# A change to a kernel

A Trainium2 kernel in raw Bass. Each change is traced through the code before it is run; then its result is given, and at the end why.

## The inputs

From the reference program:

~~~python
kernel_name = 'mk_flamingo_gated_d1_seqx_r8_f01f62'
~~~

The reference program's inputs, by name, type and shape:

~~~text
x: float32 [4, 256, 256]
fside_BxS2xS2_0: float32 [4, 256, 256]
ctx_1024: float32 [4, 256, 128]
g_xattn: float32 [1]
g_ffn: float32 [1]
L0_ffn_expert_wealth: float32 [8]
L0_ffn_conf_W: float32 [8, 256]
L0_ffn_conf_b: float32 [8]
L0_ffn_base_gate: float32 [256, 896]
L0_ffn_base_up: float32 [256, 896]
L0_ffn_base_down: float32 [896, 256]
L0_ffn_gate_A: float32 [8, 256, 64]
L0_ffn_gate_B: float32 [8, 64, 896]
L0_ffn_up_A: float32 [8, 256, 64]
L0_ffn_up_B: float32 [8, 64, 896]
L0_ffn_down_A: float32 [8, 896, 64]
L0_ffn_down_B: float32 [8, 64, 256]
~~~

## The kernel

This version passes the check below. Parts that the changes do not touch are left out, as marked.

~~~python
from contextlib import ExitStack
import concourse.bass as bass
from concourse import mybir
ALU = mybir.AluOpType
ACT = mybir.ActivationFunctionType
F32 = mybir.dt.float32
F32R = mybir.dt.float32r
I32 = mybir.dt.int32
U32 = mybir.dt.uint32
BF16 = mybir.dt.bfloat16
AX_X = mybir.AxisListType.X
P = 128
# ... lines 13 to 19 left out
    return (pairs + groups * (P - 1)) // P
def products_of(m):
    def split_product(outs, hi, lo, whi, wlo, first, last):
        n = len(outs)
        for i in range(n):
            m.matmul(outs[i], hi, whi[i], start=first, stop=False, skip_group_check=True)
        for i in range(n):
            m.matmul(outs[i], hi, wlo[i], start=False, stop=False, skip_group_check=True)
        for i in range(n):
            ins = m.matmul(outs[i], lo, whi[i], start=False, stop=last, skip_group_check=True)
        return ins
    return split_product
def build(nc, x, fside, ctxw, g_xattn, g_ffn, wealth, conf_W, conf_b,
          base_gate, base_up, base_down, gate_A, gate_B, up_A, up_B, down_A, down_B, xn, gun, yg, out):
    NB, S, H = x.shape
    I2 = ctxw.shape[2]
    E, _, R = gate_A.shape
    I = base_gate.shape[1]
    ER = E * R
    SCALING = 16.0 / 64.0
    TB = S // P
    NT = NB * TB
    HC, EC, IC = H // P, ER // P, I // P
    IH = I // 2
    K = 2
    NG = K * NT
    PAIRS = NG * P
    G = E // GE
    GR = GE * R
    PT = pair_tiles(PAIRS, G)
    assert yg.shape[0] == PAIRS + PT * P and GR == P and NG * P == 2 * NB * S
    assert PT % 2 == 1
    assert TB == 2 and HC == 2 and I2 == P and ER == 512 and IH <= 512 and fside.shape[1] == S
    stack = ExitStack()
    with stack:
        def sem(name):
            return stack.enter_context(nc.semaphore(name))
        def sb(name, shape, dt=F32, scope=stack):
            return scope.enter_context(nc.sbuf_tensor(name, shape, dt))
        def ps(name, shape, dt=F32, scope=stack):
            return scope.enter_context(nc.psum_tensor(name, shape, dt))
        xs_all = sb("x_resid", [P, NT, H])
        ident = sb("ident", [P, P])
        identb = sb("identb", [P, P], BF16)
        stage1 = ExitStack()
        with stage1:
            q1 = sb("q1", [P, 4, NB, H], F32, stage1)
            q2 = sb("q2", [P, NB, 4, I2], F32, stage1)
            confT = sb("confT", [E, NB, S], F32, stage1)
        WBu_hi = sb("WBu_hi", [P, G, I], F32R)
        WBu_lo = sb("WBu_lo", [P, G, I], F32R)
        WBg_hi = sb("WBg_hi", [P, G, I], F32R)
        WBg_lo = sb("WBg_lo", [P, G, I], F32R)
        WB_hi, WB_lo = (WBg_hi, WBu_hi), (WBg_lo, WBu_lo)
        WA_hi = sb("WA_hi", [P, HC, 2, G, GR], F32R)
        WA_lo = sb("WA_lo", [P, HC, 2, G, GR], F32R)
        WdA_hi = sb("WdA_hi", [P, IC, G, GR], F32R)
# ... lines 77 to 83 stand in the diff
        tok = sb("tok", [P, PT], I32)
        mask = sb("mask", [P, PT, GE])
        share = sb("share", [P, K, NT])
        warm = sb("warm", [P, 1])
        gates = sb("gates", [P, 2])
        base_scope = ExitStack()
        Wbase_hi = sb("Wbase_hi", [P, 2, HC, I], F32R, base_scope)
        Wbase_lo = sb("Wbase_lo", [P, 2, HC, I], F32R, base_scope)
        part1 = ExitStack()
        with part1:
            def s1(name, shape, dt=F32):
                return sb(name, shape, dt, part1)
            ones = s1("ones", [P, P])
            bst = s1("bst", [P, NT, 6])
            mv = s1("mv", [P, NT, 2])
            rstd = s1("rstd", [P, NT])
            nmr = s1("nmr", [P, NT])
            half = s1("half", [P, 2, HC])
            amx = s1("amx", [P, NB, 2, HC])
            s_rs = s1("s_rs", [P, NB, 2, HC])
            tmp8 = s1("tmp8", [P, NB, HC])
            am1 = s1("am1", [P, NB, 4])
            inv1 = s1("inv1", [P, NB, 4])
            sc1 = s1("sc1", [P, NB, 4])
            amx2 = s1("amx2", [P, NB, 2])
            s_rs2 = s1("s_rs2", [P, NB, 2])
            tmp4 = s1("tmp4", [P, NB])
            am2 = s1("am2", [P, NB, 4])
            inv2 = s1("inv2", [P, NB, 4])
            sc2 = s1("sc2", [P, NB, 4])
            sc2g = s1("sc2g", [P, NB, TB])
            bst2 = s1("bst2", [P, NT, 6])
            mv2 = s1("mv2", [P, NT, 2])
            rstd2 = s1("rstd2", [P, NT])
            nmr2 = s1("nmr2", [P, NT])
            cW = s1("cW", [E, H])
            cWT_hi = s1("cWT_hi", [P, HC, E], F32R)
            cWT_lo = s1("cWT_lo", [P, HC, E], F32R)
            rows = s1("rows", [P, 2, E])
            gin = s1("gin", [P, 2])
            rounder = s1("rounder", [P, 2])
            bids = s1("bids", [P, NT, E])
            eq = s1("eq", [P, NT, E])
            pick = s1("pick", [P, K, NT, E])
            pickb = s1("pickb", [P, NG, G], BF16)
            gp = s1("gp", [P, NG, G])
            par = s1("par", [P, NG])
            before = s1("before", [P, P])
            beforeb = s1("beforeb", [P, P], BF16)
            onesb = s1("onesb", [P, P], BF16)
            place = s1("place", [P, NG, G])
            placef = s1("placef", [P, NG])
            ptile = s1("ptile", [P, NG])
            prow = s1("prow", [P, NG])
            csum = s1("csum", [P, 3, 2 * G])
            tiles_g = s1("tiles_g", [P, G])
            start_g = s1("start_g", [P, G])
# ... lines 141 to 152 left out
            best = s1("best", [P, 2, NT])
            key = s1("key", [P, NT])
            tiebreak = s1("tiebreak", [P, E])
            dif = s1("dif", [P, NT])
            linear = ExitStack()
            with linear:
                qT = sb("qT", [P, NB, 2, HC, S], BF16, linear)
# ... lines 160 to 162 left out
            sb("qT_rows", [P, NB, 2, HC, S], BF16, part1)
            x2T_hi = s1("x2T_hi", [P, NB, HC, S], F32R)
            x2T_lo = s1("x2T_lo", [P, NB, HC, S], F32R)
            brow = s1("brow", [P, 2, 2, I])
        part2 = ExitStack()
        with part2:
# ... lines 169 to 171 left out
            xT_hi = s2("xT_hi", [P, HC, P], F32R)
            xT_lo = s2("xT_lo", [P, HC, P], F32R)
# ... lines 174 to 191 left out
        with part3:
            yr = sb("yr", [P, K, NT, H], F32, part3)
# ... lines 194 to 197 left out
        with psum:
            pG = ps("pG", [P, 2, 512], F32, psum)
            pU = ps("pU", [P, 2, 512], F32, psum)
# ... lines 201 to 206 left out
        d_raw = [sem(f"d_raw{i}") for i in range(RING)]
# ... lines 208 to 219 left out
        s_bg, s_bu, s_bgc, s_buc = sem("s_bg"), sem("s_bu"), sem("s_bgc"), sem("s_buc")
# ... lines 221 to 233 left out
        s_direct = sem("s_direct")
# ... lines 235 to 245 left out
        def view(n):
            return raw[:, n % RING, :]
        def add(moves, hi, lo, width):
            chunks.append((moves, hi, lo, width))
        def add_rows(source, hi, lo):
            for i in range(2):
                cols = slice(i * IH, (i + 1) * IH)
                add([(view(len(chunks))[:, 0:IH], source[:, cols])], hi[:, cols], lo[:, cols], IH)
        for gu, w in enumerate((base_gate, base_up)):
            for c in range(HC):
                add_rows(w[c * P:(c + 1) * P, :], Wbase_hi[:, gu, c, :], Wbase_lo[:, gu, c, :])
        for c in range(HC):
            for gu, w in enumerate((gate_A, up_A)):
                add([(view(len(chunks)).rearrange("p (e r) -> p e r", e=E), w[:, c * P:(c + 1) * P, :].rearrange("e h r -> h e r"))],
                    WA_hi[:, c, gu].rearrange("p g r -> p (g r)"), WA_lo[:, c, gu].rearrange("p g r -> p (g r)"), ER)
# ... lines 261 to 283 left out
        for n in range(NCH):
            landed.append((landed[n - RING] if n >= RING else 0) + 16 * len(chunks[n][0]))
        PRE = NT - 2
        def results(b, k):
            g0 = (k * NT + TB * b) * P
            return yg[g0:g0 + TB * P, :].rearrange("(t p) h -> p t h", p=P)
        def base_bank(t, gu):
            return pU if t >= TB and gu else pG
# ... lines 292 to 303 left out
        def _(sp):
# ... lines 305 to 309 left out
            for n, (moves, _, _, _) in enumerate(chunks):
                if n >= RING:
                    sp.wait_ge(s_wlo, n - RING + 1)
                for dst, src in moves:
                    sp.dma_start(dst, src).then_inc(d_raw[n % RING], 16)
# ... lines 315 to 324 left out
        def _(pool):
# ... lines 326 to 329 left out
            g.affine_select(out=ident[:, :], in_=ident[:, :], compare_op=ALU.not_equal, fill=1.0, base=0,
# ... lines 331 to 335 left out
            g.affine_select(out=before[:, :], in_=before[:, :], compare_op=ALU.is_ge, fill=0.0, base=-1,
# ... lines 337 to 340 left out
            for i, value in enumerate((ROUND, -ROUND)):
                g.memset(rounder[:, i:i + 1], value).then_inc(s_rounder, 1)
            for i, value in enumerate((-0.5, 0.5)):
                g.memset(half[:, i, :], value).then_inc(s_half, 1)
            for e in range(E):
                g.memset(tiebreak[:, e:e + 1], float(E - e)).then_inc(s_tiebreak, 1)
            g.iota(icol[:, :], pattern=[[1, P]], base=0, channel_multiplier=0).then_inc(s_iota, 1)
            g.iota(irow[:, :], pattern=[[1, 1]], base=0, channel_multiplier=1).then_inc(s_iota, 1)
            g.iota(ipad[:, :], pattern=[[P, PT]], base=PAIRS, channel_multiplier=1).then_inc(s_iota, 1)
            def split_lo(n):
                _, hi, lo, width = chunks[n]
                src = raw[:, n % RING, 0:width]
                if n >= CH_1:
                    src = src.rearrange("p (c h) -> p c h", h=H)
                pool.wait_ge(s_whi, n + 1)
                g.tensor_tensor(lo, src, hi, ALU.subtract).then_inc(s_wlo, 1)
            lo_done = [0]
            def lo(count):
                for _ in range(count):
                    split_lo(lo_done[0])
                    lo_done[0] += 1
            def deviations(b, source, made, root, rooted, product, done_):
                ts = slice(TB * b, TB * (b + 1))
                pool.wait_ge(made, b + 1)
                g.tensor_tensor(root[:, ts], source[:, ts, 1], half[:, 0, 0:TB], ALU.pow).then_inc(rooted, 1)
                pool.wait_ge(rooted, b + 1)
                for t in range(TB * b, TB * (b + 1)):
                    ins = g.tensor_scalar(product[:, t:t + 1], source[:, t, 0:1], root[:, t:t + 1], -1.0, ALU.mult, ALU.mult)
                ins.then_inc(done_, 1)
            def deviations1(b):
                deviations(b, mv, s_var, rstd, s_rstd, nmr, s_nmr)
            def deviations2(b):
                deviations(b, mv2, s_var2, rstd2, s_rstd2, nmr2, s_nmr2)
            def roots1(b):
                pool.wait_ge(s_ratio, b + 1)
                g.tensor_tensor(s_rs[:, b], tmp8[:, b, :].unsqueeze(1).to_broadcast([P, 2, HC]), half[:, :, :], ALU.pow).then_inc(s_srs, 1)
            def gated(b):
                pool.wait_ge(s_sg, b + 1)
                hq = dequantised(b)
                g.tensor_tensor(q2[:, b, 0:2, :], hq[:, :, 0:I2], hq[:, :, I2:2 * I2], ALU.mult).then_inc(s_a, 1)
            def roots2(b):
                pool.wait_ge(s_ratio2, b + 1)
                g.tensor_tensor(s_rs2[:, b], tmp4[:, b:b + 1].to_broadcast([P, 2]), half[:, :, 0], ALU.pow).then_inc(s_srs2, 1)
            pool.wait_ge(s_half, 2)
            deviations1(0)
            deviations1(1)
            lo(3)
            roots1(0)
            lo(1)
            deviations1(2)
            roots1(1)
            lo(5)
            roots1(2)
            deviations1(3)
            gated(0)
            lo(1)
            roots2(0)
            lo(1)
            gated(1)
# ... lines 400 to 412 stand in the diff
                if j:
                    pool.wait_ge(s_xT, j)
                g.indirect_dma_start(out=xin[:, :], out_offset=None, in_=xn,
                                     in_offset=bass.IndirectOffsetOnAxis(ap=tok[:, j:j + 1], axis=0)).then_inc(d_xin, 16)
            def gather_base(j):
                if j >= 3:
                    pool.wait_ge(s_gadd, j - 1)
                    pool.wait_ge(s_uadd, j - 1)
                g.indirect_dma_start(out=bin_[:, j % 2].rearrange("p a i -> p (a i)"), out_offset=None, in_=gun,
                                     in_offset=bass.IndirectOffsetOnAxis(ap=tok[:, j:j + 1], axis=0)).then_inc(d_bin[j % 2], 16)
            def scatter(j):
                pool.wait_ge(s_yc, j + 1)
                g.indirect_dma_start(out=yg, out_offset=bass.IndirectOffsetOnAxis(ap=dest[:, j:j + 1], axis=0),
                                     in_=yb[:, :], in_offset=None).then_inc(d_y, 16)
            pool.wait_ge(s_plan, 1)
            pool.wait_ge(d_xn, 16 * NB)
            pool.wait_ge(s_share, 3)
            gather(0)
            gather(1)
            for i in range(2):
                pool.wait_ge(d_bn[i], 16 * NT // 2)
            pool.wait_ge(s_direct, 1)
            gather_base(1)
            gather_base(2)
            for n in range(CH_1, NCH):
                split_lo(n)
            for j in range(1, PT + 3):
                if 2 <= j < PT:
                    gather(j)
                if 3 <= j < PT:
                    gather_base(j)
                if j >= 3:
                    scatter(j - 3)
            for b in range(0, NB, 2):
                pool.wait_ge(s_out1, TB * (b + 1))
                pool.wait_ge(s_second, b // 2 + 1)
                bt = slice(TB * b, TB * (b + 1))
                g.tensor_tensor(xs_all[:, bt, :], xs_all[:, bt, :], yr[:, 1, bt, :], ALU.add).then_inc(s_sum[b], 1)
        @block.scalar
        def _(act):
            a = nc.scalar
            wv = fside.rearrange("b (j p) h -> p b j h", p=P)
            for b in range(NB):
                a.dma_start(q1[:, 2:4, b, :], wv[:, b]).then_inc(d_w[b], 16)
            a.dma_start(cW[:, :], conf_W).then_inc(d_small, 16)
            a.dma_start(rows[:, 0, :], conf_b.rearrange("(a e) -> a e", a=1).to_broadcast([P, E])).then_inc(d_small, 16)
            a.dma_start(rows[:, 1, :], wealth.rearrange("(a e) -> a e", a=1).to_broadcast([P, E])).then_inc(d_small, 16)
            a.dma_start(gin[:, 0:1], g_xattn.rearrange("(a e) -> a e", a=1).to_broadcast([P, 1])).then_inc(d_small, 16)
            a.dma_start(gin[:, 1:2], g_ffn.rearrange("(a e) -> a e", a=1).to_broadcast([P, 1])).then_inc(d_small, 16)
            def split(count, end=CH_1):
                for _ in range(count):
                    if done[0] >= end:
                        break
                    n = done[0]
                    _, hi, _, width = chunks[n]
                    src = raw[:, n % RING, 0:width]
                    if n >= CH_1:
                        src = src.rearrange("p (c h) -> p c h", h=H)
                    if n == CH_U:
                        act.wait_ge(d_xn, 16 * NB)
                        act.wait_ge(s_conf, 1)
                    act.wait_ge(d_raw[n % RING], landed[n])
                    a.copy(hi, src).then_inc(s_whi, 1)
                    done[0] += 1
# ... lines 477 to 509 left out
                a.activation(hq[:, :, 0:I2], hq[:, :, 0:I2], ACT.Silu).then_inc(s_sg, 1)
            def scaled2(b):
                act.wait_ge(s_inv2, b + 1)
                for i in range(4):
                    ins = a.activation(q2[:, b, i, :], q2[:, b, i, :], ACT.Identity, scale=inv2[:, b, i:i + 1], bias=rounder[:, 0:1])
                ins.then_inc(s_t2, 1)
            def integers2(b):
                act.wait_ge(s_t2T, b + 1)
                a.activation(rows_T(b).rearrange("p a s -> p (a s)"), alpha(b)[:, :], ACT.Identity, bias=rounder[:, 1:2]).then_inc(s_q2T, 1)
            def scales_c(b):
                act.wait_ge(s_cbc, b + 1)
                a.copy(row_scales(b), alpha(b)[:, 0:S]).then_inc(s_crow, 1)
            def x2_hi(b):
                act.wait_ge(s_x2Tp, b + 1)
                a.dma_start(xn[b * S:(b + 1) * S, :].rearrange("(t p) h -> p t h", p=P), q1[:, 0:2, b, :]).then_inc(d_xn, 16)
                a.copy(x2T_hi[:, b].rearrange("p c s -> p (c s)"), alpha(b)[:, :]).then_inc(s_x2hi, 1)
            def conf_rows(b):
                act.wait_ge(s_confT, b + 1)
                a.copy(confT[:, b, :], beta(b)[0:E, 0:S]).then_inc(s_confTc, 1)
            def base_out(t):
                for gu in range(2):
                    base_half(t, gu)
                base_store(t)
            def base_half(t, gu):
                made, copied = ((s_bg, s_bgc), (s_bu, s_buc))[gu]
                act.wait_ge(made, t + 1)
                if t >= 2 and gu == 0:
                    act.wait_ge(d_bn[t % 2], 16 * (t // 2))
                a.copy(brow[:, t % 2, gu].rearrange("p (a i) -> p a i", a=2), base_bank(t, gu)[:, :, 0:IH]).then_inc(copied, 1)
            def base_store(t):
                act.wait_ge(s_bgc, t + 1)
                act.wait_ge(s_buc, t + 1)
                a.dma_start(gun[t * P:(t + 1) * P, :], brow[:, t % 2].rearrange("p a i -> p (a i)")).then_inc(d_bn[t % 2], 16)
            act.wait_ge(s_rounder, 2)
            normal1(0)
            split(2)
            normal1(1)
            split(6)
            normal1(2)
            weights_scaled(0)
            rows_scaled(0)
            integers_w(0)
            split(1)
            integers_x(0)
            rows_scaled(1)
            scales_w(0)
            weights_scaled(1)
            integers_x(1)
            silu1(0)
            act.wait_ge(d_small, 80)
            a.activation(gates[:, :], gin[:, :], ACT.Tanh).then_inc(s_gate, 1)
            integers_w(1)
            normal1(3)
            split(2)
            scales_w(1)
            rows_scaled(2)
            weights_scaled(2)
# ... lines 567 to 577 stand in the diff
            integers_w(3)
            silu1(2)
            integers2(1)
# ... lines 581 to 606 stand in the diff
            conf_rows(2)
            x2_hi(3)
            a.activation(warm[:, :], gates[:, 0:1], ACT.Sigmoid).then_inc(s_warm, 1)
# ... lines 610 to 624 stand in the diff
            base_half(5, 0)
# ... lines 626 to 633 stand in the diff
            def x_hi(j):
                act.wait_ge(s_xT, j + 1)
                if not (isinstance(j, int) and j == 0):
                    act.wait_ge(s_A, j)
                if isinstance(j, int) and j == 1:
                    act.wait_ge(s_direct, 1)
                a.copy(xT_hi[:, :, :].rearrange("p c q -> p (c q)"), pX[:, 0:H]).then_inc(s_xhi, 1)
            def xa_hi(j, first=False):
                act.wait_ge(s_xaT, j + 1)
                if not first:
                    act.wait_ge(s_u, j)
                a.copy(xaT_hi[:, :, :].rearrange("p a q -> p (a q)"), pX[:, H:H + 2 * P]).then_inc(s_xahi, 1)
            def group(j):
                src = gid[0:1, j:j + 1] if isinstance(j, int) else gid[0:1, bass.ds(j, 1)]
                return act.value_load(src, min_val=0, max_val=G - 1)
            def down_A_group(j, i, g):
                if isinstance(j, int) and j == 0:
                    act.wait_ge(s_wlo, CH_DA)
                else:
                    act.wait_ge(s_down, j)
                to, w = ((Wd_hi, WdA_hi), (Wd_lo, WdA_lo))[i]
                a.copy(to[:, :, H:H + GR], w[:, :, bass.ds(g, 1), :].rearrange("p c a r -> p c (a r)")).then_inc(s_Wd, 1)
            def silu(j):
                act.wait_ge(s_gadd, j + 1)
                a.activation(gb[:, :], gb[:, :], ACT.Silu).then_inc(s_silu, 1)
            def h_hi(j, first=False):
                act.wait_ge(s_hT, j + 1)
                if not first:
                    act.wait_ge(s_down, j)
                a.copy(hT_hi[:, :, :].rearrange("p c q -> p (c q)"),
                       pT[:, :, :].rearrange("p a q -> p (a q)")[:, 0:I]).then_inc(s_hhi, 1)
            def z_hi(j, first=False):
                act.wait_ge(s_zT, j + 1)
                if not first:
                    act.wait_ge(s_y, j)
                a.copy(zT_hi[:, :], pX[:, 0:P]).then_inc(s_zhi, 1)
            def tile(j, back2=True, back3=True, last=False):
                g = group(j - 1)
                h_hi(j - 1, not back2)
                if back2:
                    z_hi(j - 2, not back3)
                down_A_group(j - 1, 0, g)
                down_A_group(j - 1, 1, g)
                if not last:
                    x_hi(j + 1)
                silu(j)
# ... lines 680 to 687 stand in the diff
            for i in range(2):
                act.wait_ge(d_bn[i], 16 * NT // 2)
            split(NCH - CH_1, NCH)
            silu(0)
            xa_hi(1)
            tile(1, back2=False)
            tile(2, back3=False)
            with act.Fori(3, PT - 1) as j:
                tile(j)
            tile(PT - 1, last=True)
            g = group(PT - 1)
            h_hi(PT - 1)
            z_hi(PT - 2)
            down_A_group(PT - 1, 0, g)
            down_A_group(PT - 1, 1, g)
            z_hi(PT - 1)
            for b in range(0, NB, 2):
                act.wait_ge(d_rows[b][1], 16)
                for t in range(TB * b, TB * (b + 1)):
                    ins = a.activation(yr[:, 1, t, :], yr[:, 1, t, :], ACT.Copy, scale=share[:, 1, t:t + 1])
                ins.then_inc(s_second, 1)
        @block.vector
        def _(dve):
            v = nc.vector
            chains = [0]
            s_chain = sem("s_chain")
            def link(ins):
                ins.then_inc(s_chain, 1)
                chains[0] += 1
                dve.wait_ge(s_chain, chains[0])
            def weights_amax(b):
                dve.wait_ge(s_wT, b + 1)
                v.tensor_reduce(amx[:, b, 1, :], alpha(b)[:, :].rearrange("p (c s) -> p c s", c=HC), AX_X, ALU.max,
                                apply_absolute_value=True).then_inc(s_wamax, 1)
            def context_amax(b):
                dve.wait_ge(s_cT, b + 1)
                v.tensor_reduce(amx2[:, b, 1:2], beta(b)[:, 0:S], AX_X, ALU.max, apply_absolute_value=True).then_inc(s_camax, 1)
            def statistics(b, raw_, out_, made):
                ts = range(TB * b, TB * (b + 1))
                for t in ts:
                    ins = v.bn_stats(raw_[:, t, :], xs_all[:, t, :])
                link(ins)
                for t in ts:
                    ins = v.bn_aggr(out_[:, t, :], raw_[:, t, :])
                link(ins)
                vs = out_[:, TB * b:TB * (b + 1), 1]
                v.tensor_scalar(vs, vs, LN_EPS, None, ALU.add).then_inc(made, 1)
            def stats1(b):
                dve.wait_ge(d_x[b], 16)
                statistics(b, bst, mv, s_var)
            def stats2(b):
                dve.wait_ge(s_x1, b + 1)
                statistics(b, bst2, mv2, s_var2)
            def ratio(of, over, clamped, to, made):
                link(v.tensor_scalar(clamped, clamped, EPS, None, ALU.max))
                link(v.reciprocal(to, over))
                link(v.tensor_tensor(to, of, to, ALU.mult))
                v.tensor_scalar(to, to, EPS * EPS, None, ALU.max).then_inc(made, 1)
            def rows_amax(b):
                dve.wait_ge(s_xT1, b + 1)
                dve.wait_ge(s_wamax, b + 1)
                v.tensor_reduce(amx[:, b, 0, :], alpha(b)[:, :].rearrange("p (c s) -> p c s", c=HC), AX_X, ALU.max,
# ... lines 750 to 806 left out
            def logit_weights():
                dve.wait_ge(s_cWTp, 1)
                pc = beta(0)[:, 0:HC * E].rearrange("p (c e) -> p c e", c=HC)
# ... lines 810 to 860 left out
            def row(r):
                return rows[:, r, :].unsqueeze(1).to_broadcast([P, NT, E])
            def per_tile(ap):
                return ap.unsqueeze(2).to_broadcast([P, NT, E])
            dve.wait_ge(s_conf, 1)
            dve.wait_ge(d_small, 80)
            v.tensor_tensor(bids[:, :, :], A[4][:, 0:NT * E].rearrange("p (t e) -> p t e", t=NT), row(0), ALU.add).then_inc(s_logit, 1)
            dve.wait_ge(s_sig, 1)
            dve.wait_ge(s_tiebreak, E)
            tiebreak_b = tiebreak[:, :].unsqueeze(1).to_broadcast([P, NT, E])
# ... lines 871 to 898 left out
            for i, d in enumerate((1, 2)):
# ... lines 900 to 931 left out
            v.tensor_scalar(tok[:, :], dest[:, :], NT * P - 1, None, ALU.bitwise_and).then_inc(s_plan, 1)
# ... lines 933 to 937 left out
            def x_lo(j):
                dve.wait_ge(s_xhi, j + 1)
                v.tensor_tensor(xT_lo[:, :, :].rearrange("p c q -> p (c q)"), pX[:, 0:H],
                                xT_hi[:, :, :].rearrange("p c q -> p (c q)"), ALU.subtract).then_inc(s_xlo, 1)
# ... lines 942 to 964 left out
            def g_add(j, slot, first=False):
                dve.wait_ge(s_g, j + 1)
                if first:
                    v.tensor_copy(halves(gb[:, :]), pG[:, :, 0:IH]).then_inc(s_gadd, 1)
# ... lines 969 to 971 left out
                v.tensor_tensor(halves(gb[:, :]), pG[:, :, 0:IH], halves(bin_[:, slot, 0, :]), ALU.add).then_inc(s_gadd, 1)
            def u_add(j, slot, first=False):
                dve.wait_ge(s_u, j + 1)
                if first:
                    v.tensor_copy(halves(hbuf[:, :]), pU[:, :, 0:IH]).then_inc(s_uadd, 1)
                    return
                dve.wait_ge(s_hT, j)
                v.tensor_tensor(halves(hbuf[:, :]), pU[:, :, 0:IH], halves(bin_[:, slot, 1, :]), ALU.add).then_inc(s_uadd, 1)
# ... lines 980 to 1015 left out
            for i in range(2):
                dve.wait_ge(d_bn[i], 16 * NT // 2)
# ... lines 1018 to 1048 left out
        def _(pe):
# ... lines 1050 to 1052 left out
            def columns_over_rows(bank, at, columns):
                for i, column in enumerate(columns):
                    ins = m.matmul(bank[:, at + i * P:at + (i + 1) * P], column.to_broadcast([P, P]), ident[:, :], start=True, stop=True)
                return ins
            def blocks_T(bank, rows_):
                for c in range(HC):
# ... lines 1059 to 1073 left out
            def factors1(b):
                pe.wait_ge(s_srs, b + 1)
                pe.wait_ge(s_camax, b + 1)
                columns_over_rows(beta(b), 0, [s_rs[:, b, w, c:c + 1] for w in range(2) for c in range(HC)]).then_inc(s_bc, 1)
# ... lines 1078 to 1085 left out
            def products1(b):
                pe.wait_ge(s_qx, b + 1)
                pe.wait_ge(s_qw, b + 1)
                for j in range(TB):
                    for c in range(HC):
                        ins = m.matmul(alpha(b)[:, j * S:(j + 1) * S], qT[:, b, 0, c, j * P:(j + 1) * P], qT[:, b, 1, c, :],
                                       start=(c == 0), stop=(c == HC - 1))
# ... lines 1093 to 1128 left out
            def logit_weights_T():
                pe.wait_ge(d_small, 80)
                pe.wait_ge(s_deq2, 1)
                for c in range(HC):
# ... lines 1133 to 1135 left out
            def logits(b):
# ... lines 1137 to 1140 left out
                for c in range(HC):
                    ins = split_product([beta(b)[0:E, 0:S]], cWT_hi[:, c, :], cWT_lo[:, c, :],
                                        [x2T_hi[:, b, c, :]], [x2T_lo[:, b, c, :]], c == 0, c == HC - 1)
                ins.then_inc(s_confT, 1)
            def base_product(pp, gu, c, x_hi, x_lo, last):
                return split_product([pp[:, i, 0:IH] for i in range(2)], x_hi, x_lo,
                                     [Wbase_hi[:, gu, c, i * IH:(i + 1) * IH] for i in range(2)],
                                     [Wbase_lo[:, gu, c, i * IH:(i + 1) * IH] for i in range(2)], c == 0, last)
            def base_half(t, gu):
                b, q = t // TB, slice((t % TB) * P, (t % TB + 1) * P)
                made = (s_bg, s_bu)[gu]
                if t < TB:
                    pe.wait_ge(s_confTc, 1)
                    if gu:
                        pe.wait_ge(s_bgc, t + 1)
                    elif t:
                        pe.wait_ge(s_buc, t)
                elif gu == 0:
                    if t == TB:
                        pe.wait_ge(s_buc, t)
                    pe.wait_ge(s_bgc, t)
                else:
                    if t == TB:
                        pe.wait_ge(s_confTc, 2)
                    pe.wait_ge(s_buc, t)
                if t % TB == 0 and gu == 0:
                    pe.wait_ge(s_x2lo, b + 1)
                for c in range(HC):
                    if t == 0:
                        pe.wait_ge(s_wlo, 2 * (gu * HC + c + 1))
                    ins = base_product(base_bank(t, gu), gu, c, x2T_hi[:, b, c, q], x2T_lo[:, b, c, q], c == HC - 1)
                ins.then_inc(made, 1)
            def base(t):
                base_half(t, 0)
                base_half(t, 1)
# ... lines 1176 to 1191 left out
            products1(0)
            scaled_x_T(1)
            factors1(2)
            scaled_w_T(1)
            products1(1)
            gated_T(0)
            scales_w(1)
            rows_x_T(3)
            factors2(0)
            scaled_x_T(2)
            scaled_w_T(2)
            gated_T(1)
            products1(2)
            scales_w(2)
            factors1(3)
            scaled2_T(0)
            factors2(1)
            scales_c(0)
            products2(0)
            scaled_w_T(3)
            scaled_x_T(3)
            logit_weights_T()
            scaled2_T(1)
            scales_w(3)
            scales_c(1)
            products2(1)
            gated_T(2)
            products1(3)
            x2_T(0)
            factors2(2)
            logits(0)
            gated_T(3)
            base_half(0, 0)
            x2_T(1)
            factors2(3)
            scaled2_T(2)
            base_half(0, 1)
            logits(1)
            scales_c(2)
            products2(2)
            scaled2_T(3)
            base_half(1, 0)
            scales_c(3)
            products2(3)
            base_half(1, 1)
            x2_T(2)
            base_half(2, 0)
            logits(2)
            x2_T(3)
            base_half(2, 1)
            logits(3)
            pe.wait_ge(s_confTc, NB)
            pe.wait_ge(s_x2lo, 3)
            for t in range(NT):
                q = (t % TB) * P
                ins = m.transpose(A[4][:, t * E:(t + 1) * E], confT[:, t // TB, q:q + P], ident[0:E, 0:E])
# ... lines 1248 to 1254 stand in the diff
            CNT = NG * G
            pf = pickb[:, :, :].rearrange("p g e -> p (g e)")
            m.matmul(A[7][:, 0:CNT], beforeb[:, :], pf, start=True, stop=True)
            for d in range(1, NG):
                m.matmul(A[7][:, d * G:CNT], onesb[:, :], pf[:, 0:CNT - d * G], start=False, stop=True, skip_group_check=True)
# ... lines 1260 to 1274 stand in the diff
                return pe.value_load(src, min_val=0, max_val=G - 1)
            def x_T(j):
                pe.wait_ge(d_xin, 16 * (j + 1))
                for c in range(HC):
                    ins = m.transpose(pX[:, c * P:(c + 1) * P], xin[:, c * P:(c + 1) * P], ident[:, :])
                ins.then_inc(s_xT, 1)
            def project_A(j, e):
                pe.wait_ge(s_xlo, j + 1)
                for c in range(HC):
                    wsl = [w[:, c, :, bass.ds(e, 1), :].rearrange("p a g r -> p a (g r)") for w in (WA_hi, WA_lo)]
                    ins = split_product([pX[:, H:2 * H].rearrange("p (a r) -> p a r", a=2)], xT_hi[:, c, :], xT_lo[:, c, :],
                                        [wsl[0]], [wsl[1]], c == 0, c == HC - 1)
                ins.then_inc(s_A, 1)
            def xa_T(j):
                pe.wait_ge(s_xac, j + 1)
                for gu in range(2):
                    ins = m.transpose(pX[:, H + gu * P:H + (gu + 1) * P], xa[:, gu].rearrange("p e r -> p (e r)"), ident[:, :])
                ins.then_inc(s_xaT, 1)
            def expand_B(j, gu, halves_, e, first=False):
                if halves_[0] == 0:
                    if gu == 0:
                        pe.wait_ge(s_xalo, j + 1)
                    if first:
                        pe.wait_ge(s_wlo, CH_B)
                    else:
                        pe.wait_ge((s_gadd, s_uadd)[gu], j)
                pp = (pG, pU)[gu]
                for i in halves_:
                    wsl = [w[gu][:, bass.ds(e, 1), i * IH:(i + 1) * IH].rearrange("p a w -> p (a w)") for w in (WB_hi, WB_lo)]
                    ins = split_product([pp[:, i, 0:IH]], xaT_hi[:, gu, :], xaT_lo[:, gu, :], [wsl[0]], [wsl[1]], not first, True)
                if i == 1:
                    ins.then_inc((s_g, s_u)[gu], 1)
            def h_T(j, first=False):
                pe.wait_ge(s_h, j + 1)
                if not first:
                    pe.wait_ge(s_hlo, j)
                for c in range(IC):
                    ins = m.transpose(pT[:, c // 4, (c % 4) * P:(c % 4 + 1) * P], hbuf[:, c * P:(c + 1) * P], ident[:, :])
                ins.then_inc(s_hT, 1)
            def down_products(j, chunks_, first=False):
                if chunks_[0] == 0:
                    pe.wait_ge(s_hlo, j + 1)
                    pe.wait_ge(s_Wd, 2 * (j + 1))
                    if first:
                        pe.wait_ge(s_wlo, NCH)
                    else:
                        pe.wait_ge(s_yc, j)
                        pe.wait_ge(s_zc, j)
                for c in chunks_:
                    ins = split_product([pY[:, 0:H + GR]], hT_hi[:, c, :], hT_lo[:, c, :],
                                        [Wd_hi[:, c, :]], [Wd_lo[:, c, :]], c == 0, c == IC - 1)
                if c == IC - 1:
                    ins.then_inc(s_down, 1)
            def z_T(j):
                pe.wait_ge(s_zc, j + 1)
                m.transpose(pX[:, 0:P], zb[:, :, :].rearrange("p e r -> p (e r)"), ident[:, :]).then_inc(s_zT, 1)
            def down_B_products(j, e):
                pe.wait_ge(s_zlo, j + 1)
                wsl = [w[:, bass.ds(e, 1), :].rearrange("p a w -> p (a w)") for w in (WdB_hi, WdB_lo)]
                split_product([pY[:, 0:H]], zT_hi[:, :], zT_lo[:, :], [wsl[0]], [wsl[1]], False, True).then_inc(s_y, 1)
            def tile(j, back2=True, last=False):
                e = group(j)
                expand_B(j, 0, (0,), e)
                if back2:
                    z_T(j - 2)
                expand_B(j, 0, (1,), e)
                expand_B(j, 1, (0,), e)
                if back2:
                    down_B_products(j - 2, group(j - 2))
                expand_B(j, 1, (1,), e)
                if not last:
                    x_T(j + 1)
                down_products(j - 1, range(0, 3), not back2)
                if not last:
                    project_A(j + 1, group(j + 1))
                down_products(j - 1, range(3, IC - 1), not back2)
                if not last:
# ... lines 1352 to 1368 stand in the diff
            expand_B(0, 0, (0, 1), e, first=True)
            project_A(1, group(1))
            expand_B(0, 1, (0, 1), e, True)
            xa_T(1)
            h_T(0, True)
            tile(1, back2=False)
            tile(2)
            tile(3)
            with pe.Fori(4, PT - 2, 2) as j:
                tile(j)
                tile(j + 1)
            tile(PT - 1, last=True)
            z_T(PT - 2)
            down_B_products(PT - 2, group(PT - 2))
            down_products(PT - 1, range(IC))
            z_T(PT - 1)
            down_B_products(PT - 1, group(PT - 1))
_INS = ['x', 'fside_BxS2xS2_0', 'ctx_1024', 'g_xattn', 'g_ffn', 'L0_ffn_expert_wealth', 'L0_ffn_conf_W', 'L0_ffn_conf_b',
        'L0_ffn_base_gate', 'L0_ffn_base_up', 'L0_ffn_base_down', 'L0_ffn_gate_A', 'L0_ffn_gate_B', 'L0_ffn_up_A',
        'L0_ffn_up_B', 'L0_ffn_down_A', 'L0_ffn_down_B']
def kernel(**inputs):
    import numpy as _np
    import concourse.bacc as _bacc
    from concourse import mybir as _mybir
    from concourse.bass_utils import run_bass_kernel_spmd as _run
    nc = _bacc.Bacc("TRN2", target_bir_lowering=False, num_devices=1)
    arrays, args = {}, []
    for name in _INS:
        a = _np.ascontiguousarray(inputs[name])
        arrays[f"in_{name}_dram"] = a
        args.append(nc.dram_tensor(f"in_{name}_dram", a.shape, _mybir.dt.from_np(a.dtype), kind="ExternalInput").ap())
    shape = inputs['x'].shape
    tokens, pairs = shape[0] * shape[1], 2 * shape[0] * shape[1]
    tiles = pair_tiles(pairs, inputs['L0_ffn_gate_A'].shape[0] // GE)
    for name, rows, cols in (("normed", tokens, shape[2]), ("base_products", tokens, 2 * inputs['L0_ffn_base_gate'].shape[1]),
                             ("results", pairs + 128 * tiles, shape[2])):
        args.append(nc.dram_tensor(name, [rows, cols], _mybir.dt.float32, kind="Internal").ap())
    args.append(nc.dram_tensor("out_0_dram", shape, _mybir.dt.from_np(_np.dtype('float32')), kind="ExternalOutput").ap())
    build(nc, *args)
    r = _run(nc, [arrays], core_ids=[0])
    return r.results[0]["out_0_dram"]
~~~

## The check

Each version is built for the chip and then run in the instruction-level simulator with its race detector on. The run must end, and the outputs must be finite and agree with the reference within bounds. A version can fail by a data race, a semaphore race, a deadlock, NaN or inf, wrong values, a read of memory that it has not written, or a refusal by the build. The simulator fills memory that was never written with NaN and refuses most reads of bytes that still belong to an earlier tile.

## Change 1, to the kernel above

~~~diff
--- before.py
+++ after.py
@@ -77,7 +77,7 @@
         WdA_lo = sb("WdA_lo", [P, IC, G, GR], F32R)
         WdB_hi = sb("WdB_hi", [P, G, H], F32R)
         WdB_lo = sb("WdB_lo", [P, G, H], F32R)
-        RING, RW = 4, 512
+        RING, RW = 6, 512
         raw = sb("raw", [P, RING, RW])
         gid = sb("gid", [1, PT], I32)
         dest = sb("dest", [P, PT], I32)
@@ -400,13 +400,19 @@
             roots1(3)
             lo(1)
             roots2(1)
+            lo(5)
             gated(2)
             deviations2(0)
+            lo(1)
             roots2(2)
+            lo(1)
             gated(3)
             deviations2(1)
+            lo(1)
             roots2(3)
+            lo(5)
             deviations2(2)
+            lo(1)
             deviations2(3)
             lo(CH_1 - lo_done[0])
             def gather(j):
@@ -567,11 +573,13 @@
             silu1(1)
             integers_x(2)
             integers_w(2)
-            split(1)
+            split(3)
             scaled2(0)
             scales_w(2)
             integers2(0)
+            split(1)
             scales_c(0)
+            split(1)
             weights_scaled(3)
             rows_scaled(3)
             scaled2(1)
@@ -581,26 +589,33 @@
             integers_x(3)
             scales_c(1)
             normal2(0)
+            split(1)
             scales_w(3)
             x2_hi(0)
+            split(1)
             silu1(3)
+            split(2)
             conf_rows(0)
             normal2(1)
             scaled2(2)
             base_half(0, 0)
             x2_hi(1)
             integers2(2)
+            split(1)
             scaled2(3)
             base_half(0, 1)
             base_store(0)
             conf_rows(1)
             scales_c(2)
             integers2(3)
+            split(1)
             base_half(1, 0)
             scales_c(3)
+            split(1)
             normal2(2)
             base_half(1, 1)
             base_store(1)
+            split(1)
             x2_hi(2)
             normal2(3)
             base_half(2, 0)
@@ -610,15 +625,20 @@
             base_half(2, 1)
             base_store(2)
             conf_rows(3)
+            split(1)
             act.wait_ge(s_logit, 1)
             a.activation(bids[:, :, :], bids[:, :, :], ACT.Sigmoid).then_inc(s_sig, 1)
+            split(2)
             base_half(3, 0)
+            split(1)
             base_half(3, 1)
             base_store(3)
+            split(2)
             base_half(4, 0)
             act.wait_ge(s_dif, 1)
             a.activation(share[:, 0, :], dif[:, :], ACT.Sigmoid).then_inc(s_share, 1)
             a.activation(share[:, 1, :], dif[:, :], ACT.Sigmoid, scale=-1.0).then_inc(s_share, 1)
+            split(2)
             base_half(4, 1)
             base_store(4)
             split(2)
@@ -626,8 +646,9 @@
             split(2)
             base_half(5, 1)
             base_store(5)
-            split(2)
             split(CH_1)
+            for t in range(PRE, NT):
+                base_out(t)
             act.wait_ge(s_plan, 1)
             act.wait_ge(d_xn, 16 * NB)
             act.wait_ge(s_share, 3)
@@ -680,8 +701,6 @@
                 if not last:
                     xa_hi(j + 1)
             x_hi(0)
-            for t in range(PRE, NT):
-                base_out(t)
             xa_hi(0, first=True)
             a.activation(warm[:, :], gates[:, 0:1], ACT.Silu).then_inc(s_warm, 1)
             x_hi(1)
@@ -1248,7 +1267,6 @@
             ins.then_inc(s_conf, 1)
             base_half(3, 0)
             base_half(3, 1)
-            base_half(4, 0)
             pe.wait_ge(s_pickb, 1)
             pe.wait_ge(s_before, 2)
             pe.wait_ge(s_onesb, 1)
@@ -1260,15 +1278,17 @@
             for g in range(NG):
                 ins = m.matmul(A[7][:, CNT:CNT + G], onesb[:, :], pickb[:, g, :], start=False, stop=(g == NG - 1), skip_group_check=True)
             ins.then_inc(s_rank, 1)
-            base_half(4, 1)
-            base_half(5, 0)
-            base_half(5, 1)
+            base(4)
+            base(5)
+            base_half(6, 0)
             pe.wait_ge(s_atrow, 1)
             pe.wait_ge(s_attrib, 1)
             for g in range(NG):
                 ins = m.matmul(A[6][:, 0:4 * PT], atrow[:, g, :], attrib[:, g].rearrange("p a j -> p (a j)"),
                                start=(g == 0), stop=(g == NG - 1))
             ins.then_inc(s_sorted, 1)
+            base_half(6, 1)
+            base(7)
             pe.wait_ge(s_plan, 1)
             def group(j):
                 src = gid[0:1, j:j + 1] if isinstance(j, int) else gid[0:1, bass.ds(j, 1)]
@@ -1352,17 +1372,17 @@
                     xa_T(j + 1)
                 down_products(j - 1, range(IC - 1, IC), not back2)
                 h_T(j)
+            def direct(gu):
+                pe.wait_ge((s_bgc, s_buc)[gu], NT)
+                for c in range(HC):
+                    ins = base_product((pG, pU)[gu], gu, c, xT_hi[:, c, :], xT_lo[:, c, :], False)
+                return ins
             x_T(0)
-            base(PRE)
             pe.wait_ge(s_wlo, CH_A)
             project_A(0, group(0))
-            base(PRE + 1)
+            direct(0)
             xa_T(0)
-            for gu, copied in enumerate((s_bgc, s_buc)):
-                pe.wait_ge(copied, NT)
-                for c in range(HC):
-                    ins = base_product((pG, pU)[gu], gu, c, xT_hi[:, c, :], xT_lo[:, c, :], False)
-            ins.then_inc(s_direct, 1)
+            direct(1).then_inc(s_direct, 1)
             pe.wait_ge(s_xalo, 1)
             x_T(1)
             e = group(0)
~~~

### Trace

1. Hunks, in order.
 - `RING, RW = 4, 512` becomes 6: `raw` grows, `d_raw` has six semaphores, `landed` and the `s_wlo` ring wait change.
 - Pool: `lo(5)`, `lo(1)`, `lo(1)`, `lo(1)`, `lo(5)`, `lo(1)` go in among `gated`, `deviations2` and `roots2`; semaphores `s_whi`, `s_wlo`.
 - Act, four hunks: many `split` calls go in among the stage-two helpers; `s_whi`. `base_out(PRE..NT-1)` moves ahead of `act.wait_ge(s_plan, 1)`, out of the place after `x_hi(0)`.
 - PE: `base_half(4, 0)` moves after the rank matmuls; `base(4)`, `base(5)`, `base_half(6, 0)` precede the sort matmuls and `base_half(6, 1)`, `base(7)` follow; banks pG, pU, A[6], A[7].
 - PE: `direct(gu)` replaces the inline loop; `s_bgc`, `s_buc`, `s_direct`.

2. Ring. `raw` is [P, 6, 512] F32, 12288 bytes per partition instead of 8192, so 4096 more. The total cannot be formed, since allocations are left out. Slots are `n % RING` in `view`, `split`, `split_lo` and `d_raw`, and `landed[n - RING]` follows. The SP queue waits `s_wlo >= n - 5` before it refills a slot. All uses take the name, so the indexing closes. Each slot has its own semaphore, and a refill is issued only after the low part of its previous chunk. No mixed completion counts arise.

3. Handshake. Act: `act.wait_ge(d_raw[n % RING], landed[n])`, then `a.copy(hi, src).then_inc(s_whi, 1)`. Pool: `pool.wait_ge(s_whi, n + 1)`, then the subtract with `.then_inc(s_wlo, 1)`. Act can run up to six chunks ahead. Pool can never pass Act: the k-th `lo` waits for the k-th `split`.

4. Act's cumulative splits, from its printed call sequence: `split(2)` 2, `split(6)` 8, after `integers_w(0)` 9, after `normal1(3)` 11. Then, changed: after `integers_w(2)` `split(3)` 14, after `integers2(0)` 15, after `scales_c(0)` 16. Next come `weights_scaled(3)`, `rows_scaled(3)`, `scaled2(1)`, `integers_w(3)`, `silu1(2)`, `integers2(1)`, `integers_x(3)`, `scales_c(1)`, `normal2(0)`, and only then `split(1)`, 17. After `x2_hi(0)` 18, after `silu1(3)` 20, after `integers2(2)` 21, after `integers2(3)` 22, after the second `scales_c(3)` position 23, then `normal2(2)`. After `base_store(1)` 24, then `x2_hi(2)` and `normal2(3)`. After `conf_rows(3)` 25.

5. Pool's cumulative low parts: `lo(3)` 3, after `roots1(0)` 4, after `roots1(1)` 9, after `gated(0)` 10, after `roots2(0)` 11, after `roots1(3)` 12, then `roots2(1)`. Changed: `lo(5)` 17, then `gated(2)`, `deviations2(0)`, `lo(1)` 18, `roots2(2)`, 19, `gated(3)`, `deviations2(1)`, 20, `roots2(3)`, `lo(5)` 25, `deviations2(2)`, 26, `deviations2(3)`.

6. First trips. Does Act's early lead starve? Chunk 7 needs `s_wlo >= 2`; Pool's first `lo(3)` stands behind only `deviations1(0)` and `deviations1(1)`. Chunk 8 needs 3. Chunks 9 and 10 need 4 and 5; Pool reaches 9 once Act has split 9. Chunks 11 to 13 need at most 8, and Pool has 11 before `gated(1)`. These trips close.

7. Does the new `lo(5)` ask for a chunk that Act cannot yet give? Low parts 13 to 16 are met by Act's counts 14, 15 and 16. The fifth is n = 16 and waits `s_whi >= 17`. The seventeenth split stands after `normal2(0)`. What does `normal2(0)` wait for? Its body is left out. The printed facts: `deviations2(b)` is `deviations(b, mv2, s_var2, rstd2, s_rstd2, nmr2, s_nmr2)`, which makes the second norm's root and its negated mean product; `stats2(b)` feeds it; `x2_hi(b)` then stores `q1[:, 0:2, b, :]` as the normalized rows in `xn`. The second normalization cannot be made correctly without rstd2 and nmr2 of block 0, and these are written only by Pool in `deviations2(0)`.

8. Pool's order puts `deviations2(0)` after all five low parts. Pool is held at `pool.wait_ge(s_whi, 17)`; Act is held in `normal2(0)` for the `deviations2(0)` results. Each engine's stream is in order: the Trainium skill's architecture page gives each engine its own instruction stream and program counter, and a waiting instruction does not let a later one on that stream overtake it. The cycle is Act `normal2(0)` → Pool `deviations2(0)` → Pool low part 17 → Act split 17 → Act `normal2(0)`.

9. Can the count be off by one? The unchanged part gives a check. Before the change, Act had 2+6+1+2+1 = 12 splits at `integers_w(2)`, and Pool had 12 after `roots1(3)`: equal. For the first norm, Pool does `deviations1(3)` after 9 low parts and Act does `normal1(3)` after 9 splits: just enough. `done` must begin at 0, as chunk 0 needs its high part. So the seventeenth is one too many before `deviations2(0)`.

10. The later `lo(5)`, if reached, has the same shape. It takes Pool to 25 before `deviations2(2)`, while Act has only 23 splits before `normal2(2)`. Low part 24 would wait for the split that follows `base_store(1)`, after `normal2(2)`. `deviations2(3)` likewise stands after low part 26, while `normal2(3)` follows split 24. The fault occurs at more than one place.

11. `CH_U`: does a split wait `d_xn >= 16 * NB` and `s_conf >= 1` too early? Its value is left out. The splits before `s_logit` reach n = 24; safety depends on CH_U being at least 25, which is open.

12. PE moves. `base(7)` is before PE's `s_plan` wait, and Act's `base_out(6)` and `base_out(7)` now come before its own `s_plan` wait, so Act drains pG and pU without depending on the plan. `base_half(6, 0)` waits `s_bgc >= 6`, given by Act's `base_half(5, 0)`. `base_store` for t = 6 follows its two copies. No new cycle shows. `direct(0)` waits `s_bgc >= 8` and `direct(1)` waits `s_buc >= 8`; both come from `base_out(7)`. Both directs read xT_lo after `project_A(0)`'s `s_xlo` wait, which closes that use. `project_A` writes pX columns, apart from pG and pU by name; the physical bank map is left out.

13. Weighing. The Pool–Act cycle of step 8 comes well before the moved base products and holds on every schedule, as it rests on program order alone. Its one unseen link is the wait inside `normal2`, which the norm's data flow requires. The space total and `CH_U` are open but unsupported as faults. The forecast is a hang, with Pool waiting for the seventeenth high part and Act in the second norm of block 0.

Verdict before the run: it deadlocks (chance of passing: 5 in 100).

### Result

The version deadlocked.

~~~text
DeadlockException: Deadlock detected!
simulate(): machine quiescent with 21 timeline(s) still parked — deadlock:
  core 0 I-1304: parked on SemWait { wait: SyncWait { sync_type: semaphore, id: 150, ant_name: Some("s_aT"), wait_mode: sem_ge_imm, wait_value: Some(3), wait_reg: None }, receive_overhead_ns: 11 }
  core 0 I-1970: parked on SemWait { wait: SyncWait { sync_type: semaphore, id: 149, ant_name: Some("s_a"), wait_mode: sem_ge_imm, wait_value: Some(3), wait_reg: None }, receive_overhead_ns: 12 }
  core 0 I-255: parked on SemWait { wait: SyncWait { sync_type: semaphore, id: 121, ant_name: Some("s_whi"), wait_mode: sem_ge_imm, wait_value: Some(17), wait_reg: None }, receive_overhead_ns: 35 }
  core 0 I-710: parked on SemWait { wait: SyncWait { sync_type: semaphore, id: 175, ant_name: Some("s_nmr2"), wait_mode: sem_ge_imm, wait_value: Some(1), wait_reg: None }, receive_overhead_ns: 8 }
[cut]
~~~

## Trying a fix

Steps 8 and 10 found it: Pool's `s_whi` wait for 17 faces Act's `s_nmr2` wait for 1; `s_a` and `s_aT` at 3 follow from the blocked `gated(2)`. Low parts must stop at 16 before `deviations2(0)` and 23 before `deviations2(2)`, so both added `lo(5)` shrink.

~~~diff
--- before.py
+++ after.py
@@ -401,5 +401,5 @@
             lo(1)
             roots2(1)
-            lo(5)
+            lo(4)
             gated(2)
             deviations2(0)
@@ -411,5 +411,5 @@
             lo(1)
             roots2(3)
-            lo(5)
+            lo(4)
             deviations2(2)
             lo(1)
~~~

Pool's totals become 16 before `deviations2(0)`, 18 before `deviations2(1)`, 23 before `deviations2(2)` and 24 before `deviations2(3)`; Act has 16, 20, 23 and 24 splits by then. The last `lo` takes up the rest, and six slots cover Act's lead. The left-out value of `CH_U` and the bank map behind the moved base products could still hide a second fault, which seems less likely than a pass. Chance of passing: 80 in 100.

The patched version passed the check.

The pass confirms that the cycle is gone and that none hides behind it in the simulator; the patched version was not run on a chip. The patch cures the fault and adds no wait. Pool takes one low part less before `deviations2(0)` and before `deviations2(1)`, and two less before `deviations2(2)` and before `deviations2(3)`, a small part of the change's interleaving. Neither hunk was tested alone, so the need for the second rests on the count. Adding splits on Act before `normal2(0)` and `normal2(2)` is another place, which was not tried.

## Why change 1 failed

The deciding rule is that each engine runs its own stream and a wait holds what follows it. The Trainium skill's architecture page gives the separate streams; the code gives the counts. Before the change Pool took no low part between `roots2(1)` and `deviations2(3)`, so no wait for a high part past the twelfth stood in front of a second-norm root. On a chip the same waits would hang (not run).

The trace in hindsight. Steps 7 and 8 decided it.

Step 1 is false in "four hunks: many `split` calls go in": three hunks insert splits, five hunks touch Act, and one removes a `split(2)`. Step 4's "second `scales_c(3)` position" is false: Act has a single `scales_c(3)`. Step 6's "only `deviations1(0)` and `deviations1(1)`" leaves out `pool.wait_ge(s_half, 2)`.

Steps 7 and 13 inferred the wait inside the left-out `normal2`; the message's `s_nmr2` wait supports it. Step 10's second cycle is real by count, and the patched version removes it with both `lo(4)` together, which bring 25 down to 23. Step 11's bound appears one too high: the split that reaches n = 24 stands after `x2_hi(3)` and `conf_rows(3)`, which by the printed waits give what `CH_U` asks for, so 24 would also serve. The failing run left `CH_U` and the bank map open; the patched version keeps the same ring, splits and moved products, so the check finds a fault in none of them.

To carry over. When work shared between two in-order engines is interleaved by hand, compare the running counts at every cross wait: the consumer's count before it produces a value must not exceed the producer's count before it waits for that value.
